# A change to a kernel

A Trainium2 kernel in raw Bass. Each change is traced through the code before it is run; then its result is given, and at the end why.

## The inputs

The reference program's inputs, by name, type and shape:

~~~text
x: float32 [6250, 512]
src: int32 [100000]
dst: int32 [100000]
L0_gnn_t_emb: float32 [256]
L0_gnn_W: float32 [512, 512]
L0_gnn_b: float32 [512]
L0_gnn_Wt: float32 [256, 512]
L0_gnn_bt: float32 [512]
L1_gnn_Wl1: float32 [512, 512]
L1_gnn_Wr1: float32 [512, 512]
L1_gnn_b1: float32 [512]
L1_gnn_Wl2: float32 [512, 512]
L1_gnn_Wr2: float32 [512, 512]
L1_gnn_b2: float32 [512]
~~~

## The kernel

This version passes the check below. Parts that the changes do not touch are left out, as marked.

~~~python
import concourse.bass as bass
from concourse import mybir
from contextlib import ExitStack
def gnn_resnorm(nc, x, src, dst, t_emb, w0, b0, wt, bt, wl1t, wr1t, b1, wl2t, wr2t, b2, out):
    fp32, bf16 = mybir.dt.float32, mybir.dt.bfloat16
    i32, i16 = mybir.dt.int32, mybir.dt.int16
    ALU, ACT = mybir.AluOpType, mybir.ActivationFunctionType
    N, D = x.shape
    E = src.shape[0]
    P = 128
    T = -(-N // P)
    TAIL = N - (T - 1) * P
# ... lines 13 to 16 left out
    WT = 2 * T
# ... lines 18 to 20 left out
    GROUP = CH * P
    SLOTS = 8
    HR = 4
    FRONT = SLOTS * GROUP
    REAL = -(-(FRONT + E) // GROUP)
    NBLK = -(-REAL // SLOTS)
    NG = NBLK * SLOTS
    assert NBLK % 2 == 0
    STEP = 2 * FRONT
    NC = NG * CH
    QC = 8
    CQ = NC // QC
    NW = NG // HR
    assert NW < P
    SB = -(-NG // P)
# ... lines 36 to 41 left out
    EC = -(-E // P)
# ... lines 43 to 47 left out
    TX = T + 1
    WX = 2 * TX
    PAD = 20000
    MOST = FRONT + CAP * EC
    B0MAX = 2 * (MOST // STEP)
    CCOLS = -(-MOST // P) + CB
    CTILES = T + 3
    BATCH_BITS = 2 ** 11 - 1
    BLOCK_BITS = 255
# ... lines 57 to 63 stand in the diff
    BATCHES, AHEAD = 4, 2
    assert BATCHES == 2 * AHEAD
    DENSE_BLOCKS = -(-T // 2)
    OWN0 = 2 * DENSE_BLOCKS
    assert COUNT_BLOCKS + DENSE_BLOCKS + B0MAX < NBLK and OWN0 + 1 < CTILES
    GMAX = DW * (-(-CCOLS // CB) + 1)
    TWOS = [(t, min(2, T // 7 - t % (T // 7))) for t in range(T) if t % (T // 7) % 2 == 0]
    PAIRS = len(TWOS) // 7
    assert len(TWOS) == 7 * PAIRS
    HB = 34
    EPAD = NG * GROUP
    NB, BT = 7, T // 7
    assert EC % HB == 0 and NB * BT == T and EC // HB % 2 == 1
    assert CQ * QC == NC and CQ <= P and EPAD > FRONT + P * EC
    ctx = ExitStack()
    with ctx:
        def sb(name, shape, dt, scope=ctx):
            return scope.enter_context(nc.sbuf_tensor(name, shape, dt))
# ... lines 82 to 97 left out
        end_at = sb("end_at", [1, WT + 1], i32)
# ... lines 99 to 101 left out
        ones = sb("ones", [P, P], fp32)
# ... lines 103 to 106 left out
        dinv = sb("dinv", [P, T], fp32)
# ... lines 108 to 112 left out
        unsorted = sb("unsorted", [1, 8], i32)
# ... lines 114 to 116 left out
        lifted = sb("lifted", [P, 1], fp32)
# ... lines 118 to 145 left out
        n_w = sb("n_w", [P, TX, 2], fp32, mid)
        end_w = sb("end_w", [P, WX], fp32, mid)
        grp_f = sb("grp_f", [P, 2, WX], fp32, mid)
        grp_i = sb("grp_i", [P, WT], i32, mid)
        grp_s = sb("grp_s", [P, WT], i32, mid)
        end_g = sb("end_g", [P, WT], fp32, mid)
        first_i = sb("first_i", [P, 2], i32, mid)
        first_f = sb("first_f", [P, 3], fp32, mid)
        iota_w = sb("iota_w", [P, WX], fp32, mid)
        iota_s = sb("iota_s", [P, SB], fp32, mid)
        pick = sb("pick", [P, SB + 2, WT], fp32, mid)
        ended_s = sb("ended_s", [P, SB], fp32, mid)
        ended_h = sb("ended_h", [P, 1], fp32, mid)
        ended_t = sb("ended_t", [P, 1], fp32, mid)
        rooted_w = sb("rooted_w", [P, 2], fp32, mid)
        rooted_f = sb("rooted_f", [P, 2], fp32, mid)
        rooted_i = sb("rooted_i", [P, 1], i32, mid)
        half_last = sb("half_last", [P, 1], fp32, mid)
# ... lines 164 to 181 left out
        sort_gap = sb("sort_gap", [P, SORT_GAP], fp32, sort)
        sort_src = sb("sort_src", [P, EC], i32, sort)
        sort_dst = sb("sort_dst", [P, EC], i32, sort)
        sort_tile_i = sb("sort_tile_i", [P, EC], i32, sort)
        sort_tile = sb("sort_tile", [P, EC], fp32, sort)
        sort_skip = sb("sort_skip", [P, EC], fp32, sort)
        before = sb("before", [P, P], fp32, sort)
        not_before = sb("not_before", [P, P], fp32, sort)
        sort_oh = sb("sort_oh", [P, WX], fp32, sort)
        sort_at = sb("sort_at", [P, 2, WX], fp32, sort)
        place = sb("place", [P, 1], fp32, sort)
        place_i = sb("place_i", [P, 1], i32, sort)
# ... lines 194 to 200 stand in the diff
        tcol = sb("tcol", [P, KE, 2], fp32, loads)
        bin_row = sb("bin_row", [P, D], fp32, loads)
        src_f = sb("src_f", [P, QC, P], fp32, loads)
        drow_f = sb("drow_f", [P, QC, P], fp32, loads)
        loads.close()
        raw = sb("raw", [P, SLOTS, CH, D], fp32)
        columns = ExitStack()
        src_i = sb("src_i", [P, CCOLS], i32, columns)
        part_i = sb("part_i", [P, CCOLS], i32, columns)
# ... lines 210 to 217 left out
        aggT_ps = pb("aggT_ps", [P, D], fp32)
# ... lines 219 to 225 left out
        tmp_ps = [prod_ps, sum_ps[:, D:2 * D], iota_ps, sum_ps[:, 0:D]]
# ... lines 227 to 235 left out
        S = {n: sem(n) for n in names}
        slot_full = [sem(f"slot_full{n}") for n in range(SLOTS)]
        slot_read = [sem(f"slot_read{n}") for n in range(SLOTS)]
# ... lines 239 to 251 left out
        def each_block(eng, b0, L, part, step=1):
# ... lines 253 to 256 left out
        def dense_bounds(which, table, w):
            return nc.values_load_multi_w_load_instructions(
                table[0:1, bass.ds(w, 2)], engines=[which], min_val=(0 if table is dense_first else -CB * GMAX),
                max_val=GMAX, skip_runtime_bounds_check_because="counts of batches, bounded by the capped number of edges")[1]
# ... lines 261 to 289 left out
        def tile_at(w1, lag):
            return nc.s_assert_within(((w1 + 1) >> 1) - (lag + 1) // 2, 1, T, skip_runtime_bounds_check_because="the first windows are left out")
# ... lines 292 to 303 left out
        def load_columns(eng, buf, skip):
# ... lines 305 to 311 left out
            eng.dma_start(buf[P - 1:P, left:EC], hpad[0:1, 0:EC - left]).then_inc(S["dst_loaded"], 16)
        @block.sync
        def _(sp):
            load_columns(sp, dst_nat, 0)
            full = E // GROUP * GROUP
            for rows, edges in ((src_rows, src), (dst_rows, dst)):
                flat = rows.rearrange("g e -> (g e)")
                sp.dma_start(flat[FRONT:FRONT + full].rearrange("(g e) -> g e", e=GROUP),
                             edges[0:full].rearrange("(g e) -> g e", e=GROUP)).then_inc(S["edges_copied"], 16)
                sp.dma_start(flat[FRONT + full:FRONT + E].rearrange("(a e) -> a e", a=1),
                             edges[full:E].rearrange("(a e) -> a e", a=1)).then_inc(S["edges_copied"], 16)
                sp.dma_start(flat[FRONT + E:EPAD].rearrange("(a e) -> a e", a=1),
                             hpad[0:1, 0:EPAD - E - FRONT]).then_inc(S["edges_copied"], 16)
                sp.dma_start(flat[0:FRONT].rearrange("(a g e) -> a g e", a=1, e=GROUP),
                             hpad[0:1, 0:GROUP].unsqueeze(1).to_broadcast([1, SLOTS, GROUP])).then_inc(S["edges_copied"], 16)
            sp.wait_ge(S["x_tail_zero"], 1)
            sp.dma_start(X[0:TAIL, T - 2, :], x[(T - 1) * P:N, :]).then_inc(S["x_loaded"], 16)
            sp.dma_start(X[:, T - 1, :], x[0:P, :]).then_inc(S["x_loaded"], 16)
            for a in range(0, T - 2, 8):
                many = min(8, T - 2 - a)
                sp.dma_start(X[:, a:a + many, :],
# ... lines 333 to 341 stand in the diff
                                 flat[FRONT:FRONT + P * EC].rearrange("(p c) -> p c", p=P)).then_inc(S["sort_loaded"], 16)
                sp.wait_ge(S["sort_done"], 2)
            sp.nop()
            for rows, buf in ((dst_rows, drow_nat), (src_rows, src_nat)):
                flat = rows.rearrange("g e -> (g e)")
                sp.dma_start(buf[0:CQ, :, :],
                             flat.rearrange("(q p e) -> p q e", p=CQ, e=P)).then_inc(S["rows_loaded"], 16)
            for buf, p0, row in ((bin_row, 0, b0), (bin_row, 1, bt)):
# ... lines 350 to 393 left out
            with sp.Fori(0, T - 2) as t:
                t1 = nc.s_assert_within(t + 1, 1, T - 2, skip_runtime_bounds_check_because="the full tiles after the first")
                sp.wait_ge(S["norm_ready"], t1 + T)
                sp.dma_start(out[bass.ds(t1 * P, P), :], tile_of_x(t1)).then_inc(S["out_stored"], 16)
            sp.wait_ge(S["norm_ready"], 2 * T - 1)
            sp.dma_start(out[(T - 1) * P:N, :], X[0:TAIL, T - 2, :]).then_inc(S["out_stored"], 16)
# ... lines 400 to 403 left out
        def _(pool):
# ... lines 405 to 422 left out
            nc.gpsimd.iota(iota_row[:, :], [[1, P]], base=0, channel_multiplier=0,
                           allow_small_or_imprecise_dtypes=True).then_inc(S["consts_made"], 1)
            pool.wait_ge(S["consts_made"], 1)
            nc.gpsimd.affine_select(out=lifted[:, :], in_=lifted[:, :], compare_op=ALU.is_ge, fill=0.0, base=-CAP,
                                    pattern=[[0, 1]], channel_multiplier=1)
            nc.gpsimd.affine_select(out=ident[:, :], in_=ident[:, :], compare_op=ALU.not_equal, fill=1.0, base=0,
                                    pattern=[[-1, P]], channel_multiplier=1).then_inc(S["consts_made"], 1)
            pool.wait_ge(S["hist_done"], 1)
# ... lines 431 to 436 left out
            nc.gpsimd.iota(iota_s[:, :], [[P, SB]], base=0, channel_multiplier=1,
                           allow_small_or_imprecise_dtypes=True).then_inc(S["consts_made"], 1)
            pool.wait_ge(S["order_known"], 1)
            with pool.If(pool.value_load(unsorted[0:1, 0:1], min_val=0, max_val=EPAD) > 0):
# ... lines 441 to 443 left out
                nc.gpsimd.affine_select(out=not_before[:, :], in_=ones[:, :], compare_op=ALU.is_ge, fill=0.0, base=0,
                                        pattern=[[-1, P]], channel_multiplier=1).then_inc(S["sort_consts"], 1)
                last_edge = pool.to_reg(FRONT + E - 1)
                with pool.Fori(0, EC) as c:
                    pool.wait_ge(S["sort_placed"], c + 1)
                    for k, rows in enumerate((src_rows, dst_rows)):
                        pool.sem_inc(S["sort_taken"], 1)
                        nc.gpsimd.indirect_dma_start(
# ... lines 452 to 454 left out
                            bounds_check=last_edge, oob_is_err=False).then_inc(S["sort_scattered"], 16)
                pool.wait_ge(S["sort_done"], 2)
# ... lines 457 to 461 left out
            for L in range(NL):
# ... lines 463 to 469 left out
                def gather(i, half):
                    pool.wait_ge(S["idx_copied"], i + 1)
                    for n in range(SLOTS):
                        pool.wait_ge(slot_read[n], i + free_again(n, L, 0))
                        pool.sem_inc(S["slot_claimed"], 1)
# ... lines 475 to 485 left out
        def _(dve):
            v = nc.vector
            count = [0]
            def link(ins):
                count[0] += 1
                ins.then_inc(S["chain"], 1)
                dve.wait_ge(S["chain"], count[0])
            dve.sem_inc(S["prod_read"], PR + LAG)
            dve.sem_inc(S["agg_ready"], 1)
            dve.sem_inc(S["root_added"], 1 + LAG)
            dve.sem_inc(S["x_biased"], LAG)
            dve.sem_inc(S["mean_ready"], LAG)
            dve.sem_inc(S["rstd_ready"], LAG)
            dve.wait_ge(S["dst_loaded"], 16 * 8)
            dve.wait_ge(S["consts_made"], 2)
            link(v.tensor_scalar(late_ext[:, :], dst_nat[:, :], float(P), lifted[:, 0:1], ALU.is_lt, ALU.mult))
            link(v.tensor_tensor(dst_ext[:, :], dst_nat[:, :], late_ext[:, :], ALU.add))
            v.scalar_tensor_tensor(falls[:, :], dst_ext[:, :], 0.0, dst_next[:, :], ALU.add, ALU.is_gt,
                                   accum_out=fall_sum[:, :]).then_inc(S["order_read"], 1)
# ... lines 505 to 508 left out
            dve.wait_ge(S["consts_made"], 1)
            dve.wait_ge(S["order_ps"], 1)
            v.tensor_copy(unsorted[0:1, 0:1], aggT_ps[0:1, 0:1]).then_inc(S["order_known"], 1)
            def one_hots(b, half):
                dve.wait_ge(S["oh_used"], b + 1)
                lo_b = dst_lo[:, bass.ds(b * HB, HB)].unsqueeze(1).to_broadcast([P, P, HB])
                hi_b = dst_hi[:, bass.ds(b * HB, HB)].unsqueeze(1).to_broadcast([P, TX, HB])
                v.tensor_tensor(oh_lo[:, half, :, :], iota_lo[:, :, :], lo_b, ALU.is_equal)
                v.tensor_tensor(oh_hi[:, half, :, :], iota_lo[:, 0:TX, :], hi_b,
                                ALU.is_equal).then_inc(S["oh_ready"], 1)
            with dve.Fori(0, EC // HB - 1, 2) as b:
                one_hots(b, 0)
                one_hots(b + 1, 1)
            one_hots(EC // HB - 1, 0)
            dve.wait_ge(S["hist_done"], 1)
            dve.wait_ge(S["edges_copied"], 8 * 16)
            v.tensor_copy(deg[:, 0:T - 1], hist_ps[:, 1:T])
            link(v.tensor_copy(cnt[:, :], hist_ps[:, 0:TX]))
            link(v.tensor_tensor(deg[:, T - 1:T], cnt[:, 0:1], cnt[:, T:TX], ALU.add))
            v.tensor_scalar(dinv[:, :], deg[:, :], 1.0, None, ALU.add).then_inc(S["deg_made"], 1)
            link(v.tensor_scalar(rcnt[:, :], deg[:, :], 1.0, None, ALU.max))
# ... lines 530 to 613 stand in the diff
                v.tensor_copy(bin_row[0:1, :], selfT_ps[0:1, :]).then_inc(S["b0_made"], 1)
            def tile_end_counts():
                dve.wait_ge(S["ended_ps"], 1)
                v.tensor_copy(ended[0:1, 1:1 + NG], hist_ps[0:1, 0:NG])
                v.tensor_tensor_scan(rooted[0:1, 1:2 + NW], ones[0:1, 0:1 + NW], aggT_ps[0:1, 0:1 + NW], 0.0, ALU.mult, ALU.max)
                v.tensor_copy(halves[0:1, 1:2 + NW], aggT_ps[0:1, P:P + 1 + NW])
                v.tensor_copy(ended_f[0:1, :], hist_ps[0:1, 0:SB * P]).then_inc(S["ended_copied"], 1)
            def column_numbers():
                dve.wait_ge(S["tabs_made"], 2)
                link(v.tensor_copy(iota_ps[:, 0:H], iota_row[:, 0:H]))
            def relative_targets():
                dve.wait_ge(S["tabs_made"], 2)
                dve.wait_ge(S["base_ps"], 1)
                link(v.tensor_copy(dst_tab[:, :], dst_f[:, :]))
                link(v.scalar_tensor_tensor(
                    dst_f[:, CH:NC].rearrange("p (g j) -> p g j", j=CH),
                    hist_ps[:, 0:NG - 1].unsqueeze(2).to_broadcast([P, NG - 1, CH]), -float(H),
                    dst_f[:, CH:NC].rearrange("p (g j) -> p g j", j=CH), ALU.mult, ALU.add))
                v.tensor_scalar(dst_rel[:, 0:NC], dst_f[:, :], -1.0, float(H), ALU.max,
                                ALU.min).then_inc(S["rel_made"], 1)
                dve.wait_ge(S["rel_made"], 1)
            def ranges():
# ... lines 636 to 641 left out
                v.tensor_scalar(whole[:, 2:3], end_w[0:1, 1:2], whole[:, 0:1], None, ALU.mult)
                link(v.tensor_scalar(dense_i[:, 0, :], pos[:, :], float(FRONT), None, ALU.add))
                link(v.tensor_scalar(dense_f[0:1, 2, :], pos[:, :], whole[:, 2:3], float(FRONT + P - 1), ALU.add, ALU.add))
                v.tensor_copy(dense_i[:, 1, :], dense_f[0:1, 2, :])
                link(v.tensor_scalar(dense_i[:, 2, :], dense_i[:, 0, :], 7, None, ALU.arith_shift_right))
                link(v.tensor_scalar(dense_i[:, 3, :], dense_i[:, 1, :], 7, None, ALU.arith_shift_right))
                link(v.tensor_tensor(dense_i[:, 1, 0:DW], dense_i[:, 3, 1:DW + 1], dense_i[:, 2, 0:DW], ALU.subtract))
                link(v.tensor_scalar(dense_i[:, 0, 0:DW], dense_i[:, 1, 0:DW], CB - 1, None, ALU.add))
                link(v.tensor_scalar(dense_i[:, 1, 0:DW], dense_i[:, 0, 0:DW], 2, None, ALU.arith_shift_right))
                link(v.tensor_copy(dense_f[0:1, 3, 0:DW], dense_i[:, 1, 0:DW]))
                v.memset(dense_f[0:1, 4, 0:1], 0.0)
                link(v.tensor_tensor_scan(dense_f[0:1, 4, 1:DW + 1], ones[0:1, 0:DW], dense_f[0:1, 3, 0:DW], 0.0, ALU.mult,
                                          ALU.add))
                v.tensor_copy(dense_first[:, :], dense_f[0:1, 4, :])
                pairs = dense_seq[:, :].rearrange("a (w k) -> a w k", k=2)
                v.tensor_copy(pairs[:, :, 0], dense_f[0:1, 4, :])
                v.tensor_copy(dense_f[0:1, 6, DW:DW + 1], dense_f[0:1, 4, DW:DW + 1])
                link(v.scalar_tensor_tensor(dense_f[0:1, 6, 0:DW], dense_f[0:1, 4, 0:DW], float(AHEAD),
                                            dense_f[0:1, 4, 1:DW + 1], ALU.add, ALU.min))
                v.tensor_copy(pairs[:, :, 1], dense_f[0:1, 6, :])
                link(v.tensor_copy(dense_f[0:1, 5, :], dense_i[:, 2, :]))
                v.scalar_tensor_tensor(dense_shift[:, :], dense_f[0:1, 4, :], float(-CB), dense_f[0:1, 5, :], ALU.mult,
                                       ALU.add).then_inc(S["ranges_made"], 1)
            dve.wait_ge(S["x_loaded"], 16 * XL)
            for n, (first, many) in enumerate(TWOS):
                b = first // BT
                if b >= 2 and first % BT == 0:
                    dve.wait_ge((S["stage_stored0"], S["stage_stored1"])[b % 2], 16 * PAIRS * (b // 2))
                if many == 2:
# ... lines 671 to 685 stand in the diff
            dve.wait_ge(S["rel_made"], 2)
            def dense_columns():
                link(v.tensor_copy(src_i[:, :], idx_tab[:, 0:CCOLS]))
                link(v.tensor_scalar(part_i[:, :], src_i[:, :], 7, None, ALU.arith_shift_right))
                link(v.tensor_copy(key[:, :], part_i[:, :]))
                link(v.scalar_tensor_tensor(key[:, :], dst_tab[:, 0:CCOLS], float(T), key[:, :], ALU.mult, ALU.add))
                link(v.tensor_scalar(part_i[:, :], src_i[:, :], P - 1, None, ALU.bitwise_and))
                link(v.tensor_copy(src_lo[:, :], part_i[:, :]))
            def dense_batch(w, g, shift):
# ... lines 695 to 697 left out
                v.tensor_tensor(oh_src[:, bass.ds((g & (BATCHES - 1)) * P, P), :], iota_row[:, :].unsqueeze(2).to_broadcast([P, P, CB]),
                                src_lo[:, bass.ds(c, CB)].unsqueeze(1).to_broadcast([P, P, CB]), ALU.is_equal)
                v.scalar_tensor_tensor(
                    oh_key[:, bass.ds((g & (BATCHES - 1)) * KEYS, KEYS), :], iota_key[:, :].unsqueeze(2).to_broadcast([P, KEYS, CB]),
                    key_base[:, bass.ds(w, 1)], key[:, bass.ds(c, CB)].unsqueeze(1).to_broadcast([P, KEYS, CB]),
                    ALU.add, ALU.is_equal).then_inc(S["c_made"], 1)
# ... lines 704 to 717 left out
            def own_rows(L, r):
                if L == 1:
                    dve.wait_ge(S["root_ready"], r + (T * (L - 1) + 1))
                    v.tensor_tensor(tile_of_x(r), root_ps[:, :], b_all[:, :],
                                    ALU.add).then_inc(S["root_added"], 1)
                else:
                    v.tensor_tensor(tile_of_x(r), b_all[:, :], tile_of_x(r),
                                    ALU.add).then_inc(S["b2_added"], 1)
                    dve.wait_ge(S["b2_added"], r)
                    dve.wait_ge(S["root_ready"], r + (T * (L - 1) + 1))
                    v.tensor_tensor(tile_of_x(r), root_ps[:, :], tile_of_x(r),
                                    ALU.add).then_inc(S["root_added"], 1)
            def finish(L, t1):
# ... lines 731 to 736 left out
                if L == 1:
                    v.scalar_tensor_tensor(tile_of_x(t1), product(L, t1), scale, tile_of_x(t1), ALU.mult,
                                           ALU.add).then_inc(S["prod_read"], 1)
                    return
                v.scalar_tensor_tensor(tile_of_x(t1), product(L, t1), scale, tile_of_x(t1), ALU.mult, ALU.add,
                                       accum_out=column(sums, t1)).then_inc(S["prod_read"], 1)
                dve.wait_ge(S["prod_read"], t1 + (T * L + PR + LAG))
                v.tensor_scalar(column(sums, t1), column(sums, t1), -1.0 / D, None,
                                ALU.mult).then_inc(S["mean_ready"], 1)
            def add_halves(L, w1, h):
                if h == 0:
                    dve.wait_ge(S["aggT_done"], tile_at(w1, 0) + T * L)
                if h == 0:
                    dve.wait_ge(S["half_taken"], w1 + WT * L)
                    v.tensor_tensor(agg[0:H, :], sum_ps[0:H, 0:D], half_sum[:, :], ALU.add).then_inc(S["agg_ready"], 1)
                    return
                with dve.If(w1 > WT - 1):
                    dve.wait_ge(S["half_taken"], WT * (L + 1))
                    v.tensor_tensor(agg[H:P, :], sum_ps[0:H, D:2 * D], half_sum[:, :], ALU.add).then_inc(S["last_sum"], 1)
                    dve.wait_ge(S["last_sum"], L + 1)
                    v.tensor_tensor(agg[:, :], dense_ps[:, :], agg[:, :], ALU.add).then_inc(S["agg_ready"], 1)
                with dve.Else():
                    dve.wait_ge(S["half_taken"], w1 + WT * L)
                    v.tensor_tensor(agg[H:P, :], sum_ps[0:H, D:2 * D], half_sum[:, :], ALU.add).then_inc(S["agg_ready"], 1)
                dve.nop()
            def own_part(t1):
                dve.wait_ge(S["agg_ready"], t1 * 2 + 1)
                v.scalar_tensor_tensor(agg[:, :], tile_of_x(t1), column(dinv, t1), agg[:, :], ALU.mult,
                                       ALU.add).then_inc(S["own_added"], 1)
                dve.wait_ge(S["own_added"], t1)
                v.tensor_tensor(tile_of_x(t1), selfT_ps[:, :], tile_of_x(t1), ALU.add).then_inc(S["x_biased"], 1)
            def norm(L, t1):
# ... lines 769 to 772 left out
                v.tensor_scalar(tile_of_x(t1), tile_of_x(t1), column(sums, t1), column(root, t1), ALU.add,
                                ALU.mult).then_inc(S["norm_ready"], 1)
            def targets_of_end(L, end, base, half):
                g = dve.value_load(end_at[0:1, bass.ds(end, 1)], min_val=0, max_val=REAL - 1)
                dve.wait_ge(S["next_used"], end + (WT * L + 1))
                v.tensor_copy(dst_end[:, bass.ds((half & 1) * CH, CH)], dst_tab[:, bass.ds(g * CH, CH)]).then_inc(S["end_copied"], 1)
                dve.wait_ge(S["end_copied"], end + (WT * L + 1))
                for j in range(CH):
                    made = v.tensor_scalar(oh_next[:, bass.ds((half & 1) * CH + j, 1), :].rearrange("p a e -> p (a e)"),
                                           iota_row[:, 0:H], win_base[:, bass.ds(base, 1)],
                                           dst_end[:, bass.ds((half & 1) * CH + j, 1)], ALU.add, ALU.is_equal)
# ... lines 784 to 803 stand in the diff
                    v.tensor_tensor(
                        oh[:, which * HR:(which + 1) * HR, :, :].rearrange("p n j e -> p (n j) e"),
                        iota_ps[:, 0:H].unsqueeze(1).to_broadcast([P, HR * CH, H]),
                        dst_rel[:, cols].unsqueeze(2).to_broadcast([P, HR * CH, H]),
                        ALU.is_equal).then_inc(S["oh_made"], 1)
                def groups(i, b):
                    ends = halves_before(mybir.EngineType.DVE, b)
                    if L > 0:
                        rounds = rooted_before(mybir.EngineType.DVE, b)
                    for half in range(2):
                        if L > 0:
                            each(dve, rounds[half], rounds[half + 1], lambda r: own_rows(L, r), T)
                        else:
                            with dve.If(i < COUNT_BLOCKS):
                                count_edges(nc.s_assert_within(i, 0, COUNT_BLOCKS - 1,
                                                               skip_runtime_bounds_check_because="asked just here"), half)
                            dve.nop()
                        half_block(1 - half, bass.ds(b * (SLOTS * CH) + (half + 1) * HR * CH, HR * CH),
                                   slot_read[(SLOTS - 1, HR - 1)[half]], i + free_again((SLOTS - 1, HR - 1)[half], L, half))
# ... lines 823 to 848 left out
        def _(act):
            a = nc.scalar
            act.sem_inc(S["h_stored"], 16 * (HID + LAG))
            act.sem_inc(S["aggT_ready"], LAG)
            act.sem_inc(S["c_taken"], 2)
            act.sem_inc(S["squares_made"], LAG)
            act.sem_inc(S["root_taken"], LAG)
            load_columns(act, dst_next, 1)
            act.wait_ge(S["consts_made"], 1)
            a.activation(sqsum[:, 0:1], eps[:, 0:1], ACT.Sqrt)
            act.wait_ge(S["deg_made"], 1)
            a.activation(dinv[:, :], dinv[:, :], ACT.Sqrt).then_inc(S["deg_made"], 1)
            act.wait_ge(S["deg_made"], 3)
            act.wait_ge(S["x_loaded"], 16 * XL)
            def edge_tables():
                act.wait_ge(S["src_ps"], 1)
                a.activation(idx_tab[:, 0:4 * CQ], tmp_ps[0][:, 0:4 * CQ], ACT.Copy)
                a.activation(idx_tab[:, 4 * CQ:NC], tmp_ps[1][:, 0:NC - 4 * CQ], ACT.Copy).then_inc(S["tabs_made"], 1)
                act.wait_ge(S["dst_ps"], 1)
                a.activation(dst_f[:, 0:4 * CQ], tmp_ps[2][:, 0:4 * CQ], ACT.Copy)
                a.activation(dst_f[:, 4 * CQ:NC], tmp_ps[3][:, 0:NC - 4 * CQ], ACT.Copy).then_inc(S["tabs_made"], 1)
            for n, (first, many) in enumerate(TWOS):
                b = first // BT
                if b >= 2 and first % BT == 0:
# ... lines 873 to 879 stand in the diff
            a.activation(idx_tab[:, NC:NC + 2 * SLOTS * CH], idx_tab[:, bass.ds(b0 * (SLOTS * CH), 2 * SLOTS * CH)],
                         ACT.Copy).then_inc(S["tabs_made"], 1)
            act.wait_ge(S["tabs_made"], 3)
            def next_indices(to_half, of_block):
                a.activation(idx_ring[:, bass.ds(to_half * (SLOTS * CH), SLOTS * CH)],
                             idx_tab[:, bass.ds(of_block * (SLOTS * CH), SLOTS * CH)],
                             ACT.Copy).then_inc(S["idx_copied"], 1)
            def next_counts(t1):
                a.activation(cbuf[:, :], counts[:, :, :].rearrange("p t n -> p (t n)")[:, bass.ds(t1 * P - P, P)], ACT.Copy,
# ... lines 889 to 891 left out
            def take_counts(w, of):
                act.wait_ge(S["c_ready"], w + 1)
                of_nodes = of[:, 0:KEYS].rearrange("p (n h) -> p h n", n=NODE)
                a.activation(counts[:, 0:T - 1, bass.ds(w * NODE, NODE)], of_nodes[:, 1:T, :], ACT.Copy)
                a.activation(counts[:, T - 1:T, bass.ds(w * NODE, NODE)], of_nodes[:, 0:1, :],
# ... lines 897 to 909 left out
            def take_transposed(L, t1):
                act.wait_ge(S["aggT_done"], t1 + (T * L + 1))
                a.activation(aggT[:, :], aggT_ps[:, :], ACT.Copy).then_inc(S["aggT_ready"], 1)
# ... lines 913 to 928 left out
            def take_sum(L, w1, bank):
                act.wait_ge(S["sum_ready"], w1 + WT * L)
                act.wait_ge(S["agg_ready"], w1 + WT * L)
# ... lines 932 to 938 left out
            def deviation(L, t1):
# ... lines 940 to 942 left out
                a.activation(junk, tile_of_x(t1), ACT.Square, bias=column(sums, t1),
                             accum_out=column(sqsum, t1)).then_inc(S["squares_made"], 1)
# ... lines 945 to 951 left out
            for L in range(NL):
# ... lines 953 to 973 left out
                def groups(i, b):
# ... lines 975 to 983 left out
                    act.wait_ge(slot_full[SLOTS - 1], i * (16 * CH) + 16 * CH)
# ... lines 985 to 1009 left out
        def _(pe):
# ... lines 1011 to 1014 left out
            pe.sem_inc(S["oh_used"], 2)
            pe.sem_inc(S["c_used"], BATCHES)
            pe.sem_inc(S["aggT_done"], 1)
            pe.sem_inc(S["root_ready"], 1)
            for n in range(SLOTS - 1):
                pe.sem_inc(slot_read[n], 1)
            pe.sem_inc(S["next_used"], 2)
            pe.sem_inc(S["prod_ready"], LAG)
            pe.wait_ge(S["consts_made"], 2)
            pe.wait_ge(S["order_read"], 1)
            mm(aggT_ps[0:1, 0:1], fall_sum[:, :], ones[:, 0:1], start=True, stop=True).then_inc(S["order_ps"], 1)
# ... lines 1026 to 1036 left out
            mm(hist_ps[:, 0:TX], zeros[:, :], zeros[:, 0:TX], start=False, stop=True,
               skip_group_check=True).then_inc(S["hist_done"], 1)
            pe.wait_ge(S["deg_made"], 1)
            for h in range(2):
                total = mm(tmp_ps[h][:, 0:TX], ones[h * H:(h + 1) * H, :], cnt[h * H:(h + 1) * H, :], start=True, stop=True)
            total.then_inc(S["total_ps"], 1)
            pe.wait_ge(S["consts_made"], 3)
            mm(dense_rng_ps[0:1, 0:DW + 1], cnt[:, 0:1], node_mask[:, :], start=True, stop=True).then_inc(S["ranges_ps"], 1)
            pe.wait_ge(S["order_known"], 1)
            with pe.If(pe.value_load(unsorted[0:1, 0:1], min_val=0, max_val=EPAD) > 0):
                clear(aggT_ps, WX)
                with pe.Fori(0, EC) as c:
                    pe.wait_ge(S["sort_oh_made"], c + 1)
                    mm(aggT_ps[:, 0:WX], before[:, :], sort_oh[:, :], start=False, stop=True,
                       skip_group_check=True).then_inc(S["sort_ranked"], 1)
                    pe.wait_ge(S["sort_read"], c * 3 + 1)
                    mm(aggT_ps[:, 0:WX], not_before[:, :], sort_oh[:, :], start=False, stop=True,
                       skip_group_check=True).then_inc(S["sort_counted"], 1)
            pe.nop()
            pe.wait_ge(S["rows_cast"], 1)
# ... lines 1057 to 1061 left out
            pe.wait_ge(S["ended_made"], 1)
# ... lines 1063 to 1065 left out
            nc.tensor.transpose(aggT_ps[0:1, 0:P], rooted_w[:, 0:1], ident[:, :]).then_inc(S["ended_ps"], 1)
            pe.wait_ge(S["ended_copied"], 1)
            mm(hist_ps[:, 0:SB * P], ones[0:1, :], ended_f[0:1, :], start=True, stop=True).then_inc(S["base_ps"], 1)
# ... lines 1069 to 1071 left out
            mm(selfT_ps[0:2, :], ones[0:2, 0:2], bin_row[0:2, :], start=False, stop=True).then_inc(S["bias_ps"], 1)
            pe.wait_ge(S["b0_made"], 1)
            mm(selfT_ps[:, :], ones[0:1, :], bin_row[0:1, :], start=True, stop=True).then_inc(S["b0_all_ps"], 1)
# ... lines 1075 to 1166 left out
            for L in range(NL):
# ... lines 1168 to 1198 left out
                def group(i, n, first, end):
                    if n % HR == 0:
                        pe.wait_ge(S["oh_made"], i * (SLOTS // HR) + (n // HR + 1))
                    pe.wait_ge(slot_full[n], i * (16 * CH) + 16 * CH)
                    with pe.If((first & 1) > 0):
                        add_chunk(oh[:, n, :, :], n, 0, D, False).then_inc(slot_read[(n - 1) % SLOTS], 1)
                        add_chunk(oh[:, n, :, :], n, 1, D, False)
                    with pe.Else():
                        add_chunk(oh[:, n, :, :], n, 0, 0, False).then_inc(slot_read[(n - 1) % SLOTS], 1)
# ... lines 1208 to 1215 left out
                after_sums(0).then_inc(slot_read[SLOTS - 1], 1)
# ... lines 1217 to 1237 left out
~~~

## The check

Each version is built for the chip and then run in the instruction-level simulator with its race detector on. The run must end, and the outputs must be finite and agree with the reference within bounds. A version can fail by a data race, a semaphore race, a deadlock, NaN or inf, wrong values, a read of memory that it has not written, or a refusal by the build. The simulator fills memory that was never written with NaN and refuses most reads of bytes that still belong to an earlier tile.

## Change 1, to the kernel above

~~~diff
--- before.py
+++ after.py
@@ -57,7 +57,7 @@
     assert NL * NBLK <= BLOCK_BITS
     assert DW * (-(-CCOLS // CB) + 1) <= BATCH_BITS
     XL = 2 + -(-(T - 2) // 8)
-    SORT_GAP = 3600
+    SORT_GAP, LOADS_GAP = 3600, 7600
     ROUNDS_PER_HALF, ROUNDS_PER_END = 4 / 3, 0.64
     assert MOST < 2 ** 15 and NW + 1 < P
     COUNT_BLOCKS = DW // 2
@@ -194,7 +194,7 @@
         edge_val = sb("edge_val", [P, 2], i32, sort)
         sort.close()
         loads = ExitStack()
-        loads_gap = sb("loads_gap", [P, SORT_GAP], fp32, loads)
+        loads_gap = sb("loads_gap", [P, LOADS_GAP], fp32, loads)
         src_nat = sb("src_nat", [P, QC, P], i32, loads)
         drow_nat = sb("drow_nat", [P, QC, P], i32, loads)
         late_wt = sb("late_wt", [P, KE, D], fp32, loads)
@@ -333,9 +333,9 @@
                              x[(a + 1) * P:(a + 1 + many) * P, :].rearrange("(t p) d -> p t d", p=P)
                              ).then_inc(S["x_loaded"], 16)
             sp.wait_ge(S["edges_copied"], 8 * 16)
-            sp.wait_ge(S["hist_done"], 1)
             sp.wait_ge(S["order_known"], 1)
             with sp.If(sp.value_load(unsorted[0:1, 0:1], min_val=0, max_val=EPAD) > 0):
+                sp.wait_ge(S["hist_done"], 1)
                 for rows, buf in ((src_rows, sort_src), (dst_rows, sort_dst)):
                     flat = rows.rearrange("g e -> (g e)")
                     sp.dma_start(buf[:, :],
@@ -530,84 +530,88 @@
             link(v.reciprocal(rcnt[:, :], rcnt[:, :]))
             dve.wait_ge(S["deg_made"], 2)
             v.reciprocal(dinv[:, :], dinv[:, :]).then_inc(S["deg_made"], 1)
-            dve.wait_ge(S["total_ps"], 1)
-            v.tensor_copy(n_w[:, :, 0], tmp_ps[0][:, 0:TX])
-            link(v.tensor_copy(n_w[:, :, 1], tmp_ps[1][:, 0:TX]))
-            n_of = n_w[:, :, :].rearrange("p t h -> p (t h)")
-            link(v.tensor_tensor_scan(end_w[:, :], ones[:, 0:WX], n_of, 0.0, ALU.mult, ALU.add))
-            link(v.tensor_scalar(grp_f[:, 0, :], end_w[:, :], float(FRONT), None, ALU.add))
-            v.tensor_scalar(grp_f[:, 1, :], grp_f[:, 0, :], -1.0, None, ALU.add)
-            link(v.tensor_copy(first_i[:, 0:1], grp_f[:, 0, 1:2]))
-            link(v.tensor_tensor(grp_f[:, 0, :], grp_f[:, 0, :], n_of, ALU.subtract))
-            link(v.tensor_scalar(first_i[:, 1:2], first_i[:, 0:1], STEP.bit_length() - 1, None, ALU.arith_shift_right))
-            v.tensor_scalar(start_blk[:, :], first_i[0:1, 1:2], 2.0, None, ALU.mult).then_inc(S["start_made"], 1)
-            v.tensor_scalar(first_f[:, 0:1], first_i[:, 1:2], float(2 * SLOTS), None, ALU.mult)
-            link(v.tensor_scalar(first_f[:, 1:2], first_i[:, 1:2], float(2 * SLOTS // HR), None, ALU.mult))
-            dve.wait_ge(S["consts_made"], 3)
-            dve.wait_ge(S["order_known"], 1)
-            with dve.If(dve.value_load(unsorted[0:1, 0:1], min_val=0, max_val=EPAD) > 0):
-                dve.wait_ge(S["sort_loaded"], 32)
-                dve.wait_ge(S["sort_consts"], 1)
-                v.tensor_scalar(sort_tile_i[:, :], sort_dst[:, :], float(P), lifted[:, 0:1], ALU.is_lt,
-                                ALU.mult).then_inc(S["sort_made"], 1)
-                dve.wait_ge(S["sort_made"], 1)
-                v.tensor_tensor(sort_dst[:, :], sort_dst[:, :], sort_tile_i[:, :], ALU.add).then_inc(S["sort_made"], 1)
-                dve.wait_ge(S["sort_made"], 2)
-                v.tensor_scalar(sort_tile_i[:, :], sort_dst[:, :], 6, None,
-                                ALU.arith_shift_right).then_inc(S["sort_made"], 1)
-                dve.wait_ge(S["sort_made"], 3)
-                v.tensor_copy(sort_tile[:, :], sort_tile_i[:, :]).then_inc(S["sort_made"], 1)
-                dve.wait_ge(S["sort_made"], 4)
-                v.tensor_scalar(sort_skip[:, :], sort_tile[:, :], float(WX), float(2 * EPAD), ALU.is_ge,
-                                ALU.mult).then_inc(S["sort_done"], 1)
-                dve.wait_ge(S["sort_done"], 1)
-                with dve.Fori(0, EC) as c:
-                    col = bass.ds(c, 1)
-                    v.tensor_scalar(sort_oh[:, :], iota_w[:, :], sort_tile[:, col], None,
-                                    ALU.is_equal).then_inc(S["sort_oh_made"], 1)
-                    v.tensor_copy(edge_val[:, 0:1], sort_src[:, col])
-                    v.tensor_copy(edge_val[:, 1:2], sort_dst[:, col])
-                    dve.wait_ge(S["sort_ranked"], c + 1)
-                    v.tensor_tensor(sort_at[:, 0, :], aggT_ps[:, 0:WX], grp_f[:, 0, :],
-                                    ALU.add).then_inc(S["sort_read"], 1)
-                    dve.wait_ge(S["sort_read"], c * 3 + 1)
-                    v.scalar_tensor_tensor(sort_at[:, 1, :], sort_at[:, 0, :], 1.0, sort_oh[:, :], ALU.mult, ALU.mult,
-                                           accum_out=place[:, :]).then_inc(S["sort_read"], 1)
-                    dve.wait_ge(S["sort_read"], c * 3 + 2)
-                    v.tensor_tensor(place_i[:, :], place[:, :], sort_skip[:, col],
-                                    ALU.add).then_inc(S["sort_read"], 1)
-                    dve.wait_ge(S["sort_read"], c * 3 + 3)
-                    dve.sem_inc(S["sort_placed"], 1)
-                    dve.wait_ge(S["sort_counted"], c + 1)
-                    dve.wait_ge(S["sort_scattered"], (c + 1) * 32)
-                dve.sem_inc(S["sort_done"], 1)
-            dve.nop()
-            dve.wait_ge(S["rows_loaded"], 32)
-            v.tensor_scalar(drow_f[0:CQ, :, :], drow_nat[0:CQ, :, :], float(-P), None, ALU.add)
-            v.tensor_scalar(src_f[0:CQ, :, :], src_nat[0:CQ, :, :], 0.0, float(N - 1), ALU.max,
-                            ALU.min).then_inc(S["rows_cast"], 1)
-            link(v.tensor_copy(grp_i[:, :], grp_f[:, 1, 2:WX]))
-            link(v.tensor_scalar(grp_s[:, :], grp_i[:, :], 8, None, ALU.arith_shift_right))
-            v.tensor_scalar(half_last[:, :], iota_s[:, 0:1], float(HR), float(HR - 1), ALU.mult, ALU.add)
-            link(v.tensor_tensor(rooted_f[:, 0:1], iota_s[:, 0:1], first_f[:, 1:2], ALU.subtract))
-            v.tensor_scalar(rooted_f[:, 1:2], rooted_f[:, 0:1], 0.0, float(T), ALU.is_ge, ALU.mult)
-            link(v.tensor_scalar(end_g[:, :], grp_s[:, :], first_f[:, 0:1], float(REAL - 1), ALU.max, ALU.min))
-            v.tensor_copy(end_at[0:1, 0:WT], end_g[0:1, :])
-            v.tensor_copy(end_at[0:1, WT:WT + 1], end_g[0:1, 0:1])
-            for q in range(SB):
-                v.tensor_scalar(pick[:, q, :], end_g[:, :], iota_s[:, q:q + 1], 0.0, ALU.is_le,
-                                ALU.add, accum_out=ended_s[:, q:q + 1])
-            v.tensor_scalar(pick[:, SB, :], end_g[:, :], half_last[:, :], 0.0, ALU.is_le, ALU.add,
-                            accum_out=ended_h[:, :])
-            link(v.tensor_scalar(pick[:, SB + 1, 0:T], end_g[:, :].rearrange("p (t h) -> p t h", h=2)[:, :, 1],
-                                 half_last[:, :], 0.0, ALU.is_le, ALU.add, accum_out=ended_t[:, :]))
-            link(v.tensor_scalar(rooted_w[:, 0:1], rooted_f[:, 0:1], ROUNDS_PER_HALF, 1.0 + ROUNDS_PER_HALF,
-                                 ALU.mult, ALU.add))
-            link(v.scalar_tensor_tensor(rooted_w[:, 0:1], ended_h[:, :], -ROUNDS_PER_END, rooted_w[:, 0:1], ALU.mult, ALU.add))
-            link(v.tensor_scalar(rooted_i[:, :], rooted_w[:, 0:1], 0.0, float(T), ALU.max, ALU.min))
-            link(v.tensor_copy(rooted_w[:, 1:2], rooted_i[:, :]))
-            link(v.tensor_tensor(rooted_w[:, 0:1], ended_t[:, :], rooted_w[:, 1:2], ALU.max))
-            v.tensor_tensor(rooted_w[:, 0:1], rooted_w[:, 0:1], rooted_f[:, 1:2], ALU.min).then_inc(S["ended_made"], 1)
+            def group_starts():
+                dve.wait_ge(S["total_ps"], 1)
+                v.tensor_copy(n_w[:, :, 0], tmp_ps[0][:, 0:TX])
+                link(v.tensor_copy(n_w[:, :, 1], tmp_ps[1][:, 0:TX]))
+                n_of = n_w[:, :, :].rearrange("p t h -> p (t h)")
+                link(v.tensor_tensor_scan(end_w[:, :], ones[:, 0:WX], n_of, 0.0, ALU.mult, ALU.add))
+                link(v.tensor_scalar(grp_f[:, 0, :], end_w[:, :], float(FRONT), None, ALU.add))
+                v.tensor_scalar(grp_f[:, 1, :], grp_f[:, 0, :], -1.0, None, ALU.add)
+                link(v.tensor_copy(first_i[:, 0:1], grp_f[:, 0, 1:2]))
+                link(v.tensor_tensor(grp_f[:, 0, :], grp_f[:, 0, :], n_of, ALU.subtract))
+                link(v.tensor_scalar(first_i[:, 1:2], first_i[:, 0:1], STEP.bit_length() - 1, None, ALU.arith_shift_right))
+                v.tensor_scalar(start_blk[:, :], first_i[0:1, 1:2], 2.0, None, ALU.mult).then_inc(S["start_made"], 1)
+                v.tensor_scalar(first_f[:, 0:1], first_i[:, 1:2], float(2 * SLOTS), None, ALU.mult)
+                link(v.tensor_scalar(first_f[:, 1:2], first_i[:, 1:2], float(2 * SLOTS // HR), None, ALU.mult))
+                dve.wait_ge(S["consts_made"], 3)
+            def sort_edges():
+                dve.wait_ge(S["order_known"], 1)
+                with dve.If(dve.value_load(unsorted[0:1, 0:1], min_val=0, max_val=EPAD) > 0):
+                    dve.wait_ge(S["sort_loaded"], 32)
+                    dve.wait_ge(S["sort_consts"], 1)
+                    v.tensor_scalar(sort_tile_i[:, :], sort_dst[:, :], float(P), lifted[:, 0:1], ALU.is_lt,
+                                    ALU.mult).then_inc(S["sort_made"], 1)
+                    dve.wait_ge(S["sort_made"], 1)
+                    v.tensor_tensor(sort_dst[:, :], sort_dst[:, :], sort_tile_i[:, :], ALU.add).then_inc(S["sort_made"], 1)
+                    dve.wait_ge(S["sort_made"], 2)
+                    v.tensor_scalar(sort_tile_i[:, :], sort_dst[:, :], 6, None,
+                                    ALU.arith_shift_right).then_inc(S["sort_made"], 1)
+                    dve.wait_ge(S["sort_made"], 3)
+                    v.tensor_copy(sort_tile[:, :], sort_tile_i[:, :]).then_inc(S["sort_made"], 1)
+                    dve.wait_ge(S["sort_made"], 4)
+                    v.tensor_scalar(sort_skip[:, :], sort_tile[:, :], float(WX), float(2 * EPAD), ALU.is_ge,
+                                    ALU.mult).then_inc(S["sort_done"], 1)
+                    dve.wait_ge(S["sort_done"], 1)
+                    with dve.Fori(0, EC) as c:
+                        col = bass.ds(c, 1)
+                        v.tensor_scalar(sort_oh[:, :], iota_w[:, :], sort_tile[:, col], None,
+                                        ALU.is_equal).then_inc(S["sort_oh_made"], 1)
+                        v.tensor_copy(edge_val[:, 0:1], sort_src[:, col])
+                        v.tensor_copy(edge_val[:, 1:2], sort_dst[:, col])
+                        dve.wait_ge(S["sort_ranked"], c + 1)
+                        v.tensor_tensor(sort_at[:, 0, :], aggT_ps[:, 0:WX], grp_f[:, 0, :],
+                                        ALU.add).then_inc(S["sort_read"], 1)
+                        dve.wait_ge(S["sort_read"], c * 3 + 1)
+                        v.scalar_tensor_tensor(sort_at[:, 1, :], sort_at[:, 0, :], 1.0, sort_oh[:, :], ALU.mult, ALU.mult,
+                                               accum_out=place[:, :]).then_inc(S["sort_read"], 1)
+                        dve.wait_ge(S["sort_read"], c * 3 + 2)
+                        v.tensor_tensor(place_i[:, :], place[:, :], sort_skip[:, col],
+                                        ALU.add).then_inc(S["sort_read"], 1)
+                        dve.wait_ge(S["sort_read"], c * 3 + 3)
+                        dve.sem_inc(S["sort_placed"], 1)
+                        dve.wait_ge(S["sort_counted"], c + 1)
+                        dve.wait_ge(S["sort_scattered"], (c + 1) * 32)
+                    dve.sem_inc(S["sort_done"], 1)
+                dve.nop()
+            def row_numbers():
+                dve.wait_ge(S["rows_loaded"], 32)
+                v.tensor_scalar(drow_f[0:CQ, :, :], drow_nat[0:CQ, :, :], float(-P), None, ALU.add)
+                v.tensor_scalar(src_f[0:CQ, :, :], src_nat[0:CQ, :, :], 0.0, float(N - 1), ALU.max,
+                                ALU.min).then_inc(S["rows_cast"], 1)
+            def ends_and_rounds():
+                link(v.tensor_copy(grp_i[:, :], grp_f[:, 1, 2:WX]))
+                link(v.tensor_scalar(grp_s[:, :], grp_i[:, :], 8, None, ALU.arith_shift_right))
+                v.tensor_scalar(half_last[:, :], iota_s[:, 0:1], float(HR), float(HR - 1), ALU.mult, ALU.add)
+                link(v.tensor_tensor(rooted_f[:, 0:1], iota_s[:, 0:1], first_f[:, 1:2], ALU.subtract))
+                v.tensor_scalar(rooted_f[:, 1:2], rooted_f[:, 0:1], 0.0, float(T), ALU.is_ge, ALU.mult)
+                link(v.tensor_scalar(end_g[:, :], grp_s[:, :], first_f[:, 0:1], float(REAL - 1), ALU.max, ALU.min))
+                v.tensor_copy(end_at[0:1, 0:WT], end_g[0:1, :])
+                v.tensor_copy(end_at[0:1, WT:WT + 1], end_g[0:1, 0:1])
+                for q in range(SB):
+                    v.tensor_scalar(pick[:, q, :], end_g[:, :], iota_s[:, q:q + 1], 0.0, ALU.is_le,
+                                    ALU.add, accum_out=ended_s[:, q:q + 1])
+                v.tensor_scalar(pick[:, SB, :], end_g[:, :], half_last[:, :], 0.0, ALU.is_le, ALU.add,
+                                accum_out=ended_h[:, :])
+                link(v.tensor_scalar(pick[:, SB + 1, 0:T], end_g[:, :].rearrange("p (t h) -> p t h", h=2)[:, :, 1],
+                                     half_last[:, :], 0.0, ALU.is_le, ALU.add, accum_out=ended_t[:, :]))
+                link(v.tensor_scalar(rooted_w[:, 0:1], rooted_f[:, 0:1], ROUNDS_PER_HALF, 1.0 + ROUNDS_PER_HALF,
+                                     ALU.mult, ALU.add))
+                link(v.scalar_tensor_tensor(rooted_w[:, 0:1], ended_h[:, :], -ROUNDS_PER_END, rooted_w[:, 0:1], ALU.mult, ALU.add))
+                link(v.tensor_scalar(rooted_i[:, :], rooted_w[:, 0:1], 0.0, float(T), ALU.max, ALU.min))
+                link(v.tensor_copy(rooted_w[:, 1:2], rooted_i[:, :]))
+                link(v.tensor_tensor(rooted_w[:, 0:1], ended_t[:, :], rooted_w[:, 1:2], ALU.max))
+                v.tensor_tensor(rooted_w[:, 0:1], rooted_w[:, 0:1], rooted_f[:, 1:2], ALU.min).then_inc(S["ended_made"], 1)
             def biases():
                 dve.wait_ge(S["bias_ps"], 1)
                 dve.wait_ge(S["consts_made"], 2)
@@ -671,15 +675,22 @@
                     t = first + 1
                     v.tensor_scalar(stage[:, b % 2, t % BT, :], X[:, t, :], dinv[:, t:t + 1], None,
                                     ALU.mult).then_inc(S["staged_dve"], 1)
+                if n == 1:
+                    group_starts()
+                if n == 2:
+                    sort_edges()
+                    row_numbers()
+                if n == 5:
+                    ends_and_rounds()
                 if n == 8:
                     ranges()
                 if n == 10:
                     tile_end_counts()
+                if n == 13:
+                    biases()
                 if n == 16:
-                    biases()
-                if n == 20:
                     column_numbers()
-            relative_targets()
+                    relative_targets()
             b0 = first_block(dve)
             v.tensor_copy(dst_rel[:, NC:NC + SLOTS * CH], dst_rel[:, bass.ds(b0 * (SLOTS * CH), SLOTS * CH)]
                           ).then_inc(S["rel_made"], 1)
@@ -784,20 +795,21 @@
                 made.then_inc(S["next_made"], 1)
             for L in range(NL):
                 def window_end(w1):
-                    targets_of_end(L, w1, w1 + 1, w1 + 1)
                     with dve.If((w1 & 1) > 0):
                         with dve.If(w1 > FIN_AT):
                             finish(L, tile_at(w1, FIN_AT))
                         dve.nop()
+                        targets_of_end(L, w1, w1 + 1, w1 + 1)
                         add_halves(L, w1, 0)
                     with dve.Else():
+                        targets_of_end(L, w1, w1 + 1, w1 + 1)
+                        add_halves(L, w1, 1)
+                        if L == 0:
+                            own_part(tile_at(w1, 0))
                         if L != 1:
                             with dve.If(w1 > NORM_AT):
                                 norm(L, tile_at(w1, NORM_AT))
                             dve.nop()
-                        add_halves(L, w1, 1)
-                        if L == 0:
-                            own_part(tile_at(w1, 0))
                     dve.nop()
                 def half_block(which, cols, read, times):
                     dve.wait_ge(read, times)
@@ -873,7 +885,7 @@
                     act.wait_ge((S["stage_stored0"], S["stage_stored1"])[b % 2], 16 * PAIRS * (b // 2))
                 a.activation(stage[:, b % 2, first % BT, :], X[:, first, :], ACT.Copy,
                              scale=dinv[:, first:first + 1]).then_inc(S["staged_act"], 1)
-                if n == 15:
+                if n == 12:
                     edge_tables()
             act.wait_ge(S["tabs_made"], 1)
             b0 = first_block(act)
~~~

### Trace

**Step 1. The diff, hunk by hunk.**
- Constants: `LOADS_GAP = 7600` is new; `SORT_GAP` stays 3600.
- `loads_gap` grows from 14400 to 30400 bytes per partition. Every buffer of scope `loads` moves up by 16000 bytes.
- SP: `wait_ge(S["hist_done"], 1)` moves inside the unsorted `If`.
- DVE: straight code becomes `group_starts`, `sort_edges`, `row_numbers`, `ends_and_rounds`.
- DVE stage loop: these run at n = 1, 2, 2, 5. `biases` goes 16 to 13, `column_numbers` 20 to 16, and `relative_targets` moves from after the loop to n = 16.
- DVE `window_end`: `finish` goes before `targets_of_end`, and `norm` after `add_halves` and `own_part`.
- ACT: `edge_tables` goes from n = 15 to n = 12.

**Step 2. What did the removed SP wait protect?**
After `order_known`, SP now issues `sp.dma_start(buf[0:CQ, :, :], ...)` into `drow_nat` and `src_nat` while the histogram may still run on DVE and PE. The `bin_row` loads follow. The histogram operands are `oh_lo`, `oh_hi`, `iota_lo`, `dst_lo`, `dst_hi`. Their allocation lines are left out, so the overlap has to be estimated.

**Step 3. Sizes.**
The shift `grp_i >> 8` gives GROUP = 256, CH = 2, FRONT = 2048, STEP = 4096. HB = 34 with an odd quotient suits EC = 782 (E = 100000): 782/34 = 23. Then REAL = 399, NBLK = 50, NG = 400, NC = 800, CQ = 100, NW = 100, SB = 4, and EPAD = 102400 > 2048 + 100096. All asserts hold.

For bf16 one-hots, `oh_lo` takes 2·128·34·2 = 17408 bytes and `iota_lo` 8704. `oh_hi` takes 136·TX, which is 8704 for a TX of 64. `dst_lo` and `dst_hi` take 1564 each. The sum is about 37944.

If scopes `mid` and `loads` overlay that area, the `mid` buffers come first. With T = 63, `pick` is 3024, `grp_f` 1024, and `n_w`, `end_w`, `iota_w` 512 each. The three [P, WT] buffers are 504 each. Small ones pad this to about 7.2 KiB before the left-out lines.

Adding 30400 reaches about 37.8 thousand bytes plus the unseen buffers, right around the scratch end. The old 14400 would not have cleared it. T and the layout are inferred, so this is plausible, not closed.

**Step 4. Unsorted path.**
SP waits `hist_done` before filling `sort_src` and `sort_dst`. Pool waits `hist_done` before writing `not_before`. SP then waits `sort_done` ≥ 2 before the row loads. DVE makes that second increment after `sort_scattered` reaches `(c + 1) * 32` for the last c, so the old sort bytes are free and the scatters have landed.

**Step 5. Does sorting inside the stage loop deadlock?**
DVE first waits `x_loaded` 16·XL. SP issues every X load before its wait on `order_known`, and nothing printed before them needs `start_made` or sort work.

With at least 21 entries in TWOS, PAIRS ≥ 3, so n = 1 and 2 lie in block 0. The `stage_stored` wait begins at b = 2, n ≥ 6. When SP waits for `sort_done`, DVE can reach n = 2 without any stage store. `row_numbers` then waits `rows_loaded` 32, which SP issues right after. That closes it.

**Step 6. n = 5, 8, 10.**
PE's order is `total_ps`, `ranges_ps`, sort, `rows_cast`, table work, `ended_made`, `ended_ps`, `ended_copied`, `base_ps`, `bias_ps`, `b0_made`. DVE gives `rows_cast` at 2, `ended_made` at 5, `ended_copied` at 10 and `b0_made` at 13, the same order.

`ranges` reads `end_w` at n = 8, after n = 1. `ends_and_rounds` uses `iota_s`, and `consts_made` ≥ 3 is waited in `group_starts`. `first_f` and `grp_f` were written before linked instructions. `link` counts at Python call time, so `chain` targets still rise in issue order.

**Step 7. PSUM reuse.**
`group_starts` reads `tmp_ps[0]` and `tmp_ps[1]`. PE refills those banks for the edge tables only after `rows_cast`, a later DVE instruction. A DVE completion in that order covers the reads, as the queue is strict FIFO and linked waits follow the reads.

`column_numbers` writes `iota_ps`, which is `tmp_ps[2]`, behind `tabs_made` ≥ 2. That increment comes after ACT's read of it.

**Step 8. ACT at n = 12 against DVE at n = 16.**
DVE at 16 needs `tabs_made` 2. ACT at 12 may first wait stores of blocks up to two back. With PAIRS = 3, n = 12 opens block 4 and needs block 2, n = 6 to 8, which DVE has passed. ACT's `src_ps` and `dst_ps` need DVE's n = 2 and PE only.

`relative_targets` also needs `base_ps`, given after DVE's n = 10. `dst_f` is complete by then. The final copy to `dst_rel[:, NC:...]` comes after `rel_made` is waited inside `relative_targets`. No cycle.

**Step 9. Does the enlarged `loads` meet later buffers?**
`raw` and the `columns` buffers now share more bytes with `src_nat`, `late_wt`, `bin_row`, `src_f`. Gathers wait `idx_copied`, behind `tabs_made` 3, after the transposes of `src_f` were read. `src_i` is written after `base_ps` and `bias_ps` were waited.

The last reader of `bin_row`, the `b0_all_ps` matmul, is not visibly waited before `src_i`; its waiter is in left-out lines. A race there stays possible. The total SBUF space cannot be formed either.

**Step 10. `window_end`, odd w1.**
`finish` waits on a lagged product before DVE makes the next one-hots. Could PE hold that product behind `next_made`? `targets_of_end` prepares w1 + 1, and `next_used` starts at 2, so one-hots run ahead of use. `finish` takes `tile_at(w1, FIN_AT)`, an earlier tile. PE's order is left out, so this is likely sound rather than proven.

**Step 11. `window_end`, even w1.**
`add_halves(L, w1, 1)` no longer waits behind `norm`'s statistics. `own_part` touches tile t1, while `norm` touches an older tile. `own_part` waits `agg_ready` at `t1 * 2 + 1` and `own_added` at t1, both unchanged. The last window takes the `w1 > WT - 1` arm and still signals `agg_ready` once. ACT receives `agg_ready` earlier, and `norm_ready` still comes once per tile.

**Step 12. Weighing.**
No printed line gives a certain fault. The riskiest new access is the row load into `src_nat` and `drow_nat` before `hist_done`; `loads_gap = [P, LOADS_GAP]` is the line meant to close it, and the estimated sizes agree with that. Next come `bin_row` against `src_i`, a build refusal for space, then a deadlock in the lagged `finish`. The forecast is a pass, with a data race as the main alternative.

Verdict before the run: it passes the check (chance of passing: 74 in 100).

### Result

The version failed with a data race.

~~~text
RaceCondition: Single-core race (core 0)
READ(dinv) without proper synchronization with prior op WRITE(dinv) which is DVE instruction #61, but this READ is only synchronized with DVE instructions through #60.
Prior Instruction I-923 : DVE Reciprocal wait:S[deg_made]>=2 out=[dt.float32@dinv_set:[[49, 128], [1, 49]]] in=[dt.float32@dinv_set:[[49, 128], [1, 49]]]  update:S[deg_made]++1
Current Instruction I-925 : DVE TensorScalarPtr wait:S[x_loaded]>=128 out=[dt.float32@stage_set+512:[[7168, 128], [1, 512]]] in=[dt.float32@X_set+512:[[25088, 128], [1, 512]], dt.float32@dinv_set+1:[[49, 128], [1, 1]]] op0=AluOpType.mult reverse0=False op1=AluOpType.bypass reverse1=False apply_transpose=False is_tensor_scalar_addr=False is_scalar_tensor_tensor=False is_tensor_tensor_scan=False negate_second_output=False  update:S[staged_dve]++1
~~~

## Trying a fix

The message names a READ of `dinv` by I-925, the first staging multiply (`X_set+512`, `dinv_set+1`), ordered only after DVE instruction #60. The prior WRITE, I-923, is #61: `v.reciprocal(dinv[:, :], dinv[:, :])`, which gives `deg_made` its third count. I-925 waits only for `x_loaded` at 128, a DMA count. Before the change the `link` calls after the reciprocal waited on later DVE completions and so covered it. Moving that code into `group_starts`, called at n = 1, leaves no such wait before n = 0. Queue order does not make a write visible: the Trainium skill's VectorE page asks for a semaphore on a same-engine read after write. The repair can supply `deg_made` at 3. One wait before the loop covers every printed stage; ACT already has its own.

~~~diff
--- before.py
+++ after.py
@@ -667,4 +667,5 @@
                 v.scalar_tensor_tensor(dense_shift[:, :], dense_f[0:1, 4, :], float(-CB), dense_f[0:1, 5, :], ALU.mult,
                                        ALU.add).then_inc(S["ranges_made"], 1)
+            dve.wait_ge(S["deg_made"], 3)
             dve.wait_ge(S["x_loaded"], 16 * XL)
             for n, (first, many) in enumerate(TWOS):
~~~

The three counts of `deg_made` come from the DVE add, the ACT square root and the reciprocal, each ordered behind the one before. Waiting for 3 therefore proves that the reciprocal has landed, and all are issued before the wait, so no deadlock arises. No count changes. The remaining risk is a fault that this early stop hid: the row loads before `hist_done`, the space for `LOADS_GAP`, or the reordered `window_end`. A pass is more likely than not. Chance of passing: 80 in 100.

The patched version passed the check.

The run confirms the missing wait for `deg_made` at 3; the patched version was not run on a chip. The patch cures the fault: the n = 0 multiply itself needs the reciprocal, so the wait adds no order beyond that, gives up no overlap and keeps the whole change. No other printed place needs mending. `LOADS_GAP`, the moved `hist_done` wait and the new `window_end` order passed only together, so none is proven alone.

## Why change 1 failed

The rule is the Trainium skill's, on its VectorE page: the DRAIN between instructions does not make a same-engine read-after-write safe, and a per-partition scalar operand was read stale in every trial. Before the change, the first `link`, on `n_w[:, :, 1]`, protected these lines by in-order completion. No DVE engine instruction stands between here, so a chip can be harmed when `x_loaded` is already met.

The trace in hindsight. No step visited the gap between the `dinv` reciprocal and n = 0 of the stage loop. Step 6 checked `first_f` and `grp_f` before linked instructions and that `chain` targets still rise, but only for the moved code, not for what its links had protected where they stood. Listing the readers of `dinv` would have shown it: ACT has `act.wait_ge(S["deg_made"], 3)`, DVE had nothing.

Step 3 took T = 63. The message prints `dinv` with 49 columns, so T = 49, TX = 50, WX = 100, `oh_hi` is 6800 bytes by the step's own reckoning and `pick` 2352. Its totals are therefore wrong. TWOS has 28 entries and PAIRS is 4, so block 2 begins at n = 8, not 6, and n = 12 opens block 3, not 4; the conclusions of steps 5 and 8 survive.

Step 9 said that `raw` now shares more bytes with the `loads` buffers. The message shows D = 512, so with CH = 2 `raw` is 32768 bytes. If it starts where `loads_gap` started, it now meets only those buffers' bytes from 30400 on, where before it met those from 14400 on, so it shares fewer.

Step 12 said that no printed line gives a certain fault. The reciprocal, the lone `x_loaded` wait and the `dinv[:, t:t + 1]` read are all printed, and they give this one.

The suspicions about the early row loads and about `bin_row` against `src_i` concern lines that the patched version keeps, and its run reported neither.

To carry over. When a block with completion waits is moved away on one engine, list what that engine's own engine instructions wrote just before it and check that the next reader still waits for that write, or for the completion of a later engine instruction (not a `nop` or `sem_inc`) on that engine, or stands behind an explicit drain of it. On VectorE this includes its own earlier output used as a scalar operand; a wait for DMAs issued without waiting for that output, such as `x_loaded` here, does not cover it.
